# A change to a kernel

A Trainium2 kernel in Tile. Each change is traced through the code before it is run; then its result is given, and at the end why.

## The inputs

From the reference program:

~~~python
kernel_name = 'mk_sandwich_d1_jaxref_r4_7a4c79'
_drawn_inputs = setup_inputs
def setup_inputs(seed: int=0):
    np.random.seed(seed)
    _w = jnp.asarray
    def _L0_attn_setup():
        import jax, jax.numpy as jnp
        import numpy as np
        B, N, D = (8, 256, 256)
        H = 16
        HD = D // H
        key = jax.random.key(seed)
        ks = jax.random.split(key, 5)
        s = 0.02
        return {'x': jax.random.normal(ks[0], (B, N, D), dtype=jnp.float32), 'w_attn': jax.random.normal(ks[1], (D, 3 * D), dtype=jnp.float32) * s, 'b_attn': jnp.zeros((3 * D,), dtype=jnp.float32), 'w_proj': jax.random.normal(ks[2], (D, D), dtype=jnp.float32) * s, 'b_proj': jnp.zeros((D,), dtype=jnp.float32)}
    _L0_attn_in = _L0_attn_setup()
    def _L0_ffn_setup():
        import jax, jax.numpy as jnp
        import numpy as np
        D_IN, D_HID = (256, 1024)
        def _ternary(key, shape):
            return jax.random.randint(key, shape, -1, 2).astype(jnp.float32)
        def _tlin(x, w, s):
            return jnp.einsum('bsi,oi->bso', x, w) * s
        key = jax.random.key(seed)
        ks = jax.random.split(key, 12)
        inv = lambda fan: 1.0 / np.sqrt(fan).astype(np.float32)
        return {'x': jax.random.normal(ks[0], (4, 512, D_IN), dtype=jnp.float32), 'w1_w': _ternary(ks[1], (D_HID, D_IN)), 'w1_s': jax.random.uniform(ks[2], (D_HID,), dtype=jnp.float32) * inv(D_IN), 'w2_w': _ternary(ks[3], (D_HID, D_IN)), 'w2_s': jax.random.uniform(ks[4], (D_HID,), dtype=jnp.float32) * inv(D_IN), 'h1_w': _ternary(ks[5], (D_HID, D_HID)), 'h1_s': jax.random.uniform(ks[6], (D_HID,), dtype=jnp.float32) * inv(D_HID), 'h2_w': _ternary(ks[7], (D_HID, D_HID)), 'h2_s': jax.random.uniform(ks[8], (D_HID,), dtype=jnp.float32) * inv(D_HID), 'w3_w': _ternary(ks[9], (D_IN, D_HID)), 'w3_s': jax.random.uniform(ks[10], (D_IN,), dtype=jnp.float32) * inv(D_HID)}
    _L0_ffn_in = _L0_ffn_setup()
    _d = {'L0_attn_x': _L0_attn_in['x'], 'L0_attn_w_attn': _L0_attn_in['w_attn'], 'L0_attn_b_attn': _L0_attn_in['b_attn'], 'L0_attn_w_proj': _L0_attn_in['w_proj'], 'L0_attn_b_proj': _L0_attn_in['b_proj'], 'L0_ffn_w1_w': _L0_ffn_in['w1_w'], 'L0_ffn_w1_s': _L0_ffn_in['w1_s'], 'L0_ffn_w2_w': _L0_ffn_in['w2_w'], 'L0_ffn_w2_s': _L0_ffn_in['w2_s'], 'L0_ffn_h1_w': _L0_ffn_in['h1_w'], 'L0_ffn_h1_s': _L0_ffn_in['h1_s'], 'L0_ffn_h2_w': _L0_ffn_in['h2_w'], 'L0_ffn_h2_s': _L0_ffn_in['h2_s'], 'L0_ffn_w3_w': _L0_ffn_in['w3_w'], 'L0_ffn_w3_s': _L0_ffn_in['w3_s']}
    _x0 = _d['L0_attn_x']
    _d['L0_attn_x'] = jax.random.normal(jax.random.fold_in(jax.random.key(seed), 1), (1, 4096, 256), dtype=_x0.dtype)
    del _x0
    return _d
def setup_inputs(seed=0):
    import zlib
    import numpy as np
    out = dict(_drawn_inputs(seed))
    spreads = {'L0_attn_b_attn': (0.0, 0.1), 'L0_attn_b_proj': (0.0, 0.1)}
    factors = {}
    for name, (base, spread) in spreads.items():
        noise = np.random.default_rng([zlib.crc32(name.encode()), seed]).standard_normal(out[name].shape)
        drawn = base * np.exp(spread * noise) if base else spread * noise
        out[name] = jnp.asarray(drawn.astype(out[name].dtype))
    for name, factor in factors.items():
        out[name] = (out[name] * factor).astype(out[name].dtype)
    return out
~~~

## The kernel

This version passes the check below. Parts that the changes do not touch are left out, as marked.

~~~python
from collections import deque
from contextlib import ExitStack
from itertools import chain, cycle
import concourse.bass as bass
import concourse.tile as tile
from concourse import mybir
from concourse._compat import with_exitstack
from concourse.masks import make_identity
F32 = mybir.dt.float32
F32R = mybir.dt.float32r
AF = mybir.ActivationFunctionType
ALU = mybir.AluOpType
AX = mybir.AxisListType
PSUM = bass.MemoryType.PSUM
P = 128
QB = 512
NT = QB // P
NEG = -1.0e30
EPS = 1e-5
LAG = 2
EARLY = 2
LEAD = 3
class Background:
    BESIDE, PE, ACT, HEAD = "beside", "pe", "act", "head"
    def __init__(self, beside=lambda: None):
        self.work = deque()
        self.beside = beside
    def piece(self, gen):
        done = next(gen, False)
        while done == self.BESIDE:
            self.beside()
            done = next(gen, False)
        return done
    def add(self, name, gen, size, products=0):
        self.work.append([name, gen, size, True, products])
    def run(self, job):
        job[2] = max(job[2] - 1, 0)
        job[4] -= job[3] == self.PE
        job[3] = self.piece(job[1])
        if job[3] is False:
            self.work.remove(job)
        return job[3] is not False
    def step(self):
        while self.work:
            if self.run(self.work[0]):
                return
    def pace(self, left):
        for _ in range(-(-sum(size for _, _, size, *_ in self.work) // left)):
            self.step()
    def beat(self, slack, places):
        crowded = sum(job[4] for job in self.work) > places
        acts = min(slack + 1, 3) if slack else int(crowded)
        for job in list(self.work):
            first = job is self.work[0]
            if job[3] == self.ACT:
                while acts and job[3] == self.ACT:
                    acts -= 1
                    self.run(job)
            elif job[3] == self.PE:
                if first and (slack or crowded):
                    self.run(job)
            elif first or job[3] != self.HEAD:
                self.run(job)
    def finish(self, name=None):
        while self.work and (name is None or any(w[0] == name for w in self.work)):
            self.step()
@with_exitstack
def sandwich_kernel(
    ctx: ExitStack,
    tc: tile.TileContext,
# ... lines 71 to 86 left out
):
    nc = tc.nc
    S, D = x.shape
    F = w1.shape[1]
    H = 16
    HD = D // H
    HW = 32
    VW = HD + 1
    G = H // 4
    NB = S // QB
    DC = D // P
    FC = F // P
    SCALE = HD ** -0.5
    const = ctx.enter_context(tc.tile_pool(name="const", bufs=1))
    lent = []
    xpool = ctx.enter_context(tc.tile_pool(name="xpool", bufs=3))
    scratch = ctx.enter_context(
        tc.tile_pool(name="scratch", bufs=1, space=bass.MemoryType.DRAM)
    )
    stat = ctx.enter_context(tc.tile_pool(name="stat", bufs=3))
    def rows(src, j):
        return src[j * QB : (j + 1) * QB, :].rearrange("(t p) d -> p t d", p=P)
    def load_block(j, src=x):
        t = xpool.tile([P, NT, D], F32, tag="x", name=f"x{j}")
        nc.sync.dma_start(out=t, in_=rows(src, j))
        return t
    x1 = [
        scratch.tile([QB, D], F32, tag=f"x1_{j}", name=f"x1_{j}") for j in range(NB)
    ]
    xb = {j: load_block(j) for j in range(2)}
    flag = ctx.enter_context(tc.tile_pool(name="flag", bufs=1)).tile(
# ... lines 118 to 120 left out
    rounded = {
        key: scratch.tile(list(src.shape), F32, tag=f"r_{key}", name=f"r_{key}")
        for key, src in sources.items()
    }
    ident = const.tile([P, P], F32, tag="ident", name="ident")
    make_identity(nc, ident)
    neghalf = const.tile([P, NT], F32, tag="neghalf", name="neghalf")
    nc.gpsimd.memset(neghalf, -0.5)
    def layernorm_stats(src, mv, t):
        st = stat.tile([P, nc.vector.BN_STATS_DIM], F32, tag="bn", name="bn")
        nc.vector.bn_stats(st, src)
        nc.vector.bn_aggr(mv[:, t, :], st)
    def mean_of(src, mv, t):
        lent.append(True)
        junk = const.tile([P, D], F32, tag="junk", name="junk")
        nc.scalar.activation(
            junk, src, AF.Identity, scale=-1.0 / D, accum_out=mv[:, t, 0:1]
        )
    def spread_of(src, mv, t):
        lent.append(True)
        junk = const.tile([P, D], F32, tag="junk", name="junk")
        nc.scalar.activation(
            junk, src, AF.Square, bias=mv[:, t, 0:1], accum_out=mv[:, t, 1:2]
        )
    def rstd_of(mv):
        ve = stat.tile([P, NT], F32, tag="ve", name="ve")
        nc.gpsimd.tensor_scalar(ve, mv[:, :, 1], 1.0 / D, EPS, ALU.mult, ALU.add)
        rstd = stat.tile([P, NT], F32, tag="rstd", name="rstd")
        nc.gpsimd.tensor_tensor(rstd, ve, neghalf, ALU.pow)
        return rstd
    def shift_and_scale(dst, src, mv, rstd, t, engine):
        engine.tensor_scalar(
            dst, src, mv[:, t, 0:1], rstd[:, t : t + 1], ALU.add, ALU.mult
        )
    def layernorm_rstd(mv):
        n = mv.shape[1]
        ve = stat.tile([P, n], F32, tag=f"ve{n}", name="ve")
        nc.vector.tensor_scalar_add(ve, mv[:, :, 1], EPS)
        rstd = stat.tile([P, n], F32, tag=f"rstd{n}", name="rstd")
        nc.gpsimd.tensor_tensor(rstd, ve, neghalf[:, 0:n], ALU.pow)
        return rstd
    def normalize(dst, src, mv, rstd, t, engine=nc.vector):
        engine.tensor_scalar(
            dst, src, mv[:, t, 0:1], rstd[:, t : t + 1], ALU.subtract, ALU.mult
        )
    pieces = ctx.enter_context(tc.tile_pool(name="pieces", bufs=1))
    def piece(tag, name, dtype=F32):
        return pieces.tile([P, QB], dtype, tag=tag, name=name)
    def weight_pieces(key, tags):
        return {
            (c, o): piece(tag, f"{key}_{c}_{o}", F32R) for (c, o), tag in tags.items()
        }
    spare = [f"{t}{i}" for t in ("wqk", "full", "hi", "lo") for i in range(2)]
    TAGS = {key: {(c, o): spare.pop(0) for c in range(DC) for o in range(2)} for key in ("w1", "w2")}
    for key, at in (("h1", 0), ("h2", FC)):
        TAGS[key] = {(c, o): f"k{at + c}_{o}" for o in range(2) for c in range(FC)}
    def load_pieces(src, tiles):
        for (c, o), t in tiles.items():
            nc.sync.dma_start(
                out=t.bitcast(F32), in_=src[c * P : (c + 1) * P, o * QB : (o + 1) * QB]
            )
    wp = const.tile([P, DC, D], F32, tag="wp", name="wp")
    bp = const.tile([P, D], F32, tag="bp", name="bp")
    weighed = [scratch.tile([G, P, QB], F32, tag=f"av_{j}", name=f"avd_{j}") for j in range(NB)]
    inverse = [scratch.tile([H, QB], F32, tag=f"inv_{j}", name=f"invd_{j}") for j in range(NB)]
    PREP, PROJECT, NORM = 26, 28, 12
    def project(j, room):
        last = j == NB - 1
        xj = room.block(j)
        nc.sync.dma_start(out=xj, in_=rows(x, j))
        sums = stat.tile([P, H * QB // P], F32, tag="sums", name=f"sums_{j}")
        heads = weighed[j].rearrange("g (h e) n -> (g h) e n", e=HW)
        nc.sync.dma_start(out=sums, in_=heads[:, HD, :].rearrange("h (a n) -> h a n", a=8))
        for _ in range(5 if 1 < j < NB - 1 else 3):
# ... lines 195 to 206 left out
        for _ in range(4):
            yield True
        for c in range(DC):
            nc.gpsimd.tensor_tensor(oT[:, c, :], oT[:, c, :], inv[:, c, :], ALU.mult)
            yield True
        yield True
        yield Background.PE
        y = room.tokens(j)
        mv = stat.tile([P, NT, 2], F32, tag="mv", name=f"mvy_{j}")
        for half in range(0, NT, 2):
            ps = room.bank(f"py_{j}_{half}").rearrange("p (t f) -> p t f", t=2)
            for t in range(2):
                yield Background.BESIDE
                for c in range(DC):
                    nc.tensor.matmul(
                        ps[:, t, :],
                        lhsT=oT[:, c, (half + t) * P : (half + t + 1) * P],
                        rhs=wp[:, c, :],
                        start=(c == 0),
                        stop=(c == DC - 1),
                    )
            if last:
                nc.vector.tensor_tensor(
                    y[:, half : half + 2, :],
                    ps,
                    bp[:, None, :].to_broadcast([P, 2, D]),
                    ALU.add,
                )
                for t in range(half, half + 2):
                    layernorm_stats(y[:, t, :], mv, t)
            else:
                lent.append(True)
                nc.scalar.copy(y[:, half : half + 2, :], ps)
                nc.gpsimd.tensor_tensor(
                    y[:, half : half + 2, :],
                    y[:, half : half + 2, :],
                    bp[:, None, :].to_broadcast([P, 2, D]),
                    ALU.add,
                )
            yield Background.PE if half < NT - 2 else Background.ACT
        if not last:
            for t in range(NT):
                mean_of(y[:, t, :], mv, t)
                yield Background.ACT
                spread_of(y[:, t, :], mv, t)
                yield Background.ACT if t < NT - 1 else True
        rstd = (layernorm_rstd if last else rstd_of)(mv)
        for t in range(NT):
            (normalize if last else shift_and_scale)(
                y[:, t, :], y[:, t, :], mv, rstd, t, nc.gpsimd
            )
            nc.gpsimd.tensor_tensor(y[:, t, :], y[:, t, :], xj[:, t, :], ALU.add)
            yield True
        nc.sync.dma_start(out=rows(x1[j], 0), in_=y)
        yield True
    def norm_block(j, room, done, early=None):
        if early is None:
            xb[j] = load_block(0, x1[j])
            for _ in range(3):
                yield True
        else:
            xb[j] = early
        xj = xb[j]
        mv = stat.tile([P, NT, 2], F32, tag="mv", name=f"mvf_{j}")
        for t in range(NT):
            layernorm_stats(xj[:, t, :], mv, t)
            yield True
        rstd = layernorm_rstd(mv)
        xh = room.tokens(j)
        for t in range(NT):
            normalize(xh[:, t, :], xj[:, t, :], mv, rstd, t)
        yield True
        if early is not None:
            yield True
        pts = [room.bank(f"ptf_{j}_{c}") for c in range(DC)]
# ... lines 282 to 288 left out
    ALL_ENGINES = {
        mybir.EngineType.PE,
        mybir.EngineType.Pool,
        mybir.EngineType.DVE,
# ... lines 293 to 295 left out
    def load_scale(pool, src, tag):
        s = pool.tile([P, FC], F32, tag=tag, name=tag)
        nc.gpsimd.dma_start(out=s, in_=src.rearrange("(c p) -> p c", p=P))
        return s
    s1 = load_scale(const, w1_s, "s1")
    s2 = load_scale(const, w2_s, "s2")
    sh1 = load_scale(const, h1_s, "sh1")
    sh2 = load_scale(const, h2_s, "sh2")
    xT0 = []
    with ExitStack() as actx:
        aw = actx.enter_context(tc.tile_pool(name="aw", bufs=1))
        kv = actx.enter_context(tc.tile_pool(name="kv", bufs=1))
        wk2 = actx.enter_context(tc.tile_pool(name="wk2", bufs=2))
        wk1 = actx.enter_context(tc.tile_pool(name="wk1", bufs=1))
        qp = actx.enter_context(tc.tile_pool(name="qp", bufs=3))
        ep = actx.enter_context(tc.tile_pool(name="ep", bufs=5))
        ps_s = actx.enter_context(tc.tile_pool(name="ps_s", bufs=2, space=PSUM))
        ps_av = actx.enter_context(tc.tile_pool(name="ps_av", bufs=1, space=PSUM))
        ps_m = actx.enter_context(tc.tile_pool(name="ps_m", bufs=3, space=PSUM))
        def bank(name):
            return ps_m.tile([P, 512], F32, tag="m", name=name)
        def two_banks(name):
            return ps_s.tile([P, 2, QB], F32, tag="s", name=name)
        class Room:
            def bank(self, name):
                return two_banks(name)[:, 0, :]
            def block(self, j):
                return xpool.tile([P, NT, D], F32, tag="x", name=f"x{j}")
            def features(self, j):
                return [wk1.tile([P, DC, QB], F32, tag=t, name=f"{t}o_{j}") for t in ("o", "T")]
            def tokens(self, j):
                return wk1.tile([P, NT, D], F32, tag="y", name=f"y_{j}")
# ... lines 328 to 330 left out
        wv = aw.tile([P, DC, D], F32, tag="wv", name="wv")
# ... lines 332 to 334 left out
        bv = aw.tile([P, DC], F32, tag="bv", name="bv")
        nc.scalar.dma_start(out=bv, in_=b_attn[2 * D : 3 * D].rearrange("(c p) -> p c", p=P))
        bqk = aw.tile([P, 2 * DC], F32, tag="bqk", name="bqk")
        nc.scalar.dma_start(out=bqk, in_=b_attn[0 : 2 * D].rearrange("(s p) -> p s", p=P))
        nc.vector.tensor_scalar(bqk[:, 0:DC], bqk[:, 0:DC], SCALE, None, ALU.mult)
        two = aw.tile([P, 2], F32, tag="two", name="two")
        nc.vector.tensor_reduce(
            two,
            ident.rearrange("p (i pr e) -> p pr i e", i=2, pr=2)[:, :, :, 0:2],
            AX.XY,
            ALU.add,
        )
        identr = aw.tile([P, P], F32R, tag="identr", name="identr")
        nc.vector.tensor_copy(identr, ident)
        ones = [aw.tile([P, P], F32R, tag=f"ones{pr}", name=f"ones{pr}") for pr in range(2)]
# ... lines 350 to 353 left out
        mask = aw.tile([P, QB], F32, tag="mask", name="mask")
# ... lines 355 to 365 left out
        halves_of = {
            (s, j): scratch.tile([H, 2, 2, HD, QB], F32, tag=f"{s}_{j}", name=f"{s}_{j}")
            for s in "kq"
            for j in range(NB)
        }
        def features(j, s, c, engine):
            i = "qk".index(s)
            ps = two_banks(f"p{s}_{j}_{c}")[:, 0, :]
# ... lines 374 to 395 left out
            for half, part in enumerate((hi, lo)):
                for d in range(2):
                    at = (d, half) if i else (half, d)
                    nc.sync.dma_start(
                        out=halves_of[s, j][8 * c : 8 * (c + 1), at[0], at[1]], in_=part
                    )
        def load_rows(tag, name, key, j, h):
            t = (piece if key == "k" else query)(tag, name, F32R)
            nc.sync.dma_start(
                out=t.bitcast(F32),
                in_=halves_of[key, j][h : h + 2].rearrange("h a b d n -> (h a b d) n"),
            )
            return t
        def query(tag, name, dtype):
            return qp.tile([P, QB], dtype, tag=tag, name=name)
        def queries(j, g):
            qT[j, g] = [
                load_rows(f"q{pr}", f"q{pr}_{j}_{g}", "q", j, 4 * g + 2 * pr) for pr in range(2)
            ]
        chunks = [(n, c) for n in range(G * NB) for c in range(n // G + 1)]
        RING = 2 * NB
        kT, asked = {}, [0]
        def keys(n, c):
            for pr in range(2):
                kT[n, c, pr] = load_rows(
                    f"k{asked[0] % RING}_{pr}", f"k{n}_{c}_{pr}", "k", c, 4 * (n % G) + 2 * pr
                )
            asked[0] += 1
        def ask(n, kt):
            while asked[0] < len(chunks) and chunks[asked[0]][0] <= n + 2:
                if asked[0] >= RING and chunks[asked[0] - RING] >= (n, (kt - 1) // NT):
                    return
                if n >= 2 * G and kt % 2:
                    return
                keys(*chunks[asked[0]])
                if n >= 2 * G:
                    return
        xTs = {}
        def prep(j, engine=nc.gpsimd):
            xj = xb[j] if j in xb else load_block(j)
            for _ in range(2):
                yield True
            yield Background.ACT
            mv = stat.tile([P, NT, 2], F32, tag="mv", name=f"mv_{j}")
            ahead = j < 2
            for t in range(NT):
                if ahead:
                    layernorm_stats(xj[:, t, :], mv, t)
                else:
                    mean_of(xj[:, t, :], mv, t)
                    yield Background.ACT
                    spread_of(xj[:, t, :], mv, t)
                yield Background.ACT if t < NT - 1 else True
            v_j = kv.tile([P, NT, H * VW + HD], F32, tag=f"v{j}", name=f"v{j}")
            vb.append(v_j)
            nc.gpsimd.memset(v_j[:, :, H * VW :], 0.0)
            v_heads = v_j[:, :, 0 : H * VW].rearrange("p t (h e) -> p t h e", e=VW)
            nc.gpsimd.memset(v_heads[:, :, :, HD:VW], 1.0)
            rstd = (layernorm_rstd if ahead else rstd_of)(mv)
            for t in range(NT):
                (normalize if ahead else shift_and_scale)(
                    xj[:, t, :], xj[:, t, :], mv, rstd, t, engine
                )
                yield True
            for _ in range(2):
                yield True
            yield Background.PE
            xT = xTs[j] = wk1.tile([P, DC, QB], F32, tag="T", name=f"xT_{j}")
            ps = two_banks(f"pt_{j}")
            for c in range(DC):
                for t in range(NT):
                    nc.tensor.transpose(
                        ps[:, c, t * P : (t + 1) * P], xj[:, t, c * P : (c + 1) * P], ident
                    )
            lent.append(True)
            nc.scalar.copy(xT, ps)
            yield Background.PE
            for s in "kq":
                for c in range(DC):
                    yield from features(j, s, c, engine)
                    yield Background.PE
            for half in range(0, NT, 2):
                ps = two_banks(f"pv_{j}_{half}")[:, 0, :].rearrange("p (t f) -> p t f", t=2)
                for t in range(2):
                    yield Background.BESIDE
                    for c in range(DC):
                        nc.tensor.matmul(
                            ps[:, t, :],
                            lhsT=xT[:, c, (half + t) * P : (half + t + 1) * P],
                            rhs=wv[:, c, :],
                            start=(c == 0),
                            stop=(c == DC - 1),
                        )
                lent.append(True)
                nc.scalar.copy(
                    v_heads[:, half : half + 2, :, 0:HD],
                    ps.rearrange("p t (h d) -> p t h d", d=HD),
                )
                yield Background.PE if half < NT - 2 else True
        def maxima(j, g):
            mcol = mcols[g % 2]
            neg = stat.tile([P, NT, 4], F32, tag="neg", name=f"neg_{j}_{g}")
            for t in range(NT):
                mx = stat.tile([P, 4, NB], F32, tag="mx", name=f"mx_{j}_{g}_{t}")
                for c in range(j + 1):
                    n = QB if c < j else (t + 1) * P
                    yield [(j, g, t, c, pr, n, mx, neg, mcol) for pr in (1, 0)]
        class MaxUnit:
            def __init__(self, j, g, t, c, pr, n, mx, neg, mcol):
                self.at = j, g, t, c, pr
                self.n, self.mx, self.neg, self.mcol = n, mx, neg, mcol
                self.ps = {h: bank(f"pm_{j}_{g}_{t}_{c}_{h}") for h in (2 * pr, 2 * pr + 1)}
                self.diagonal = c == j
            def products(self):
                j, g, t, c, pr = self.at
                n = self.n
                for i, ps in enumerate(self.ps.values()):
                    r = slice(i * P // 2, (i + 1) * P // 2)
                    nc.tensor.matmul(
                        ps[:, 0:n],
                        lhsT=qT[j, g][pr][r, t * P : (t + 1) * P],
                        rhs=kT[G * j + g, c, pr][r, 0:n],
                        start=True,
                        stop=True,
                    )
            def finish(self, hold=False):
                j, g, t, c, pr = self.at
                n = self.n
                heads = list(self.ps.items())
                if hold:
                    h, ps = heads.pop(0)
                    held = const.tile(
                        [P, QB], F32, tag=f"xT0{'hl'[c % 2]}", name=f"held_{j}_{g}_{t}_{c}"
                    )
                    nc.scalar.copy(held[:, 0:n], ps[:, 0:n])
                    heads.append((h, held))
                for h, ps in heads:
                    if not self.diagonal and hold and ps is held:
                        nc.vector.tensor_scalar(
                            held[:, 0:n],
                            held[:, 0:n],
                            -3.0e38,
                            None,
                            ALU.max,
                            ALU.max,
                            accum_out=self.mx[:, h, c : c + 1],
                        )
                        continue
                    if not self.diagonal:
                        nc.vector.tensor_reduce(
                            self.mx[:, h, c : c + 1], ps[:, 0:n], AX.X, ALU.max
                        )
                        continue
                    nc.vector.tensor_tensor_reduce(
                        out=ps[:, 0:n],
                        in0=ps[:, 0:n],
                        in1=mask[:, QB - n : QB],
                        scale=1.0,
                        scalar=-3.0e38,
                        op0=ALU.add,
                        op1=ALU.max,
                        accum_out=self.mx[:, h, c : c + 1],
                    )
                if not (self.diagonal and pr == 0):
                    return False
                neg, mcol = self.neg, self.mcol
                nc.vector.tensor_reduce(
                    neg[:, t, :], self.mx[:, :, 0 : j + 1], AX.X, ALU.max, negate=True
                )
                if t < NT - 1:
                    return False
                high = stat.tile([P, NT, 4], F32R, tag="high", name=f"high_{j}_{g}")
                nc.vector.tensor_copy(high, neg)
                col = mcol.rearrange("p t (i pr e) -> p t pr i e", i=2, pr=2)
                by_pair = [a.rearrange("p t (pr i) -> p t pr i", pr=2) for a in (neg, high)]
                nc.vector.tensor_copy(col[:, :, :, :, 0], by_pair[1])
                nc.vector.tensor_tensor(col[:, :, :, :, 1], *by_pair, ALU.subtract)
                return True
            def to_rows(self):
# ... lines 575 to 584 left out
                mrow = wk2.tile([P, QB], F32R, tag="mrow", name=f"mrow_{j}_{g}")
# ... lines 586 to 588 left out
        class ScoreUnit:
            def __init__(self, j, g, kt, pr, alone=False):
                self.at = j, g, kt, pr
                c, tt = divmod(kt, NT)
                self.k = kT[G * j + g, c, pr][:, tt * P : (tt + 1) * P]
                self.diagonal = c == j
                self.q0 = tt * P if self.diagonal else 0
                name = f"s_{j}_{g}_{kt}_{pr}"
                if alone:
                    self.ps = [bank(f"{name}_{i}") for i in range(2)]
                else:
                    both = ps_s.tile([P, 2, QB], F32, tag="s", name=name)
                    self.ps = [both[:, i, :] for i in range(2)]
                self.sources = [p[:, None, :] for p in self.ps] if alone else [both]
            def products(self):
                j, g, kt, pr = self.at
                for m in range(2):
                    for i in range(2):
                        r = slice(i * P // 2, (i + 1) * P // 2)
                        nc.tensor.matmul(
                            self.ps[i][:, self.q0 :],
                            lhsT=(self.k, ones[pr])[m][r, :],
                            rhs=(qT[j, g][pr], mT[j, g])[m][r, self.q0 :],
                            start=(m == 0),
                            stop=(m == 1),
                        )
            def finish(self):
                j, g, kt, pr = self.at
                q0 = self.q0
                e = ep.tile([P, 2, QB], F32, tag="e", name=f"e_{j}_{g}_{kt}_{pr}")
                at = 0
                for ps in self.sources:
                    n = ps.shape[1]
                    nc.scalar.activation(e[:, at : at + n, q0:], ps[:, :, q0:], AF.Exp)
                    at += n
                if self.diagonal:
                    at = e[:, :, q0 : q0 + P]
                    nc.gpsimd.affine_select(
                        out=at,
                        in_=at,
                        compare_op=ALU.is_ge,
                        fill=0.0,
                        base=0,
                        pattern=[[0, 2], [1, P]],
                        channel_multiplier=-1,
                    )
                return e
        class Values:
            def __init__(self):
                self.queue = deque()
                self.av = None
            def add(self, j, g, kt, q0, es, now):
                self.queue.append((now + LAG, j, g, kt, q0, es))
            def step(self, now):
                if not self.queue or self.queue[0][0] > now:
                    return
                _, j, g, kt, q0, es = self.queue.popleft()
                last = NT * (j + 1) - 1
                if self.av is None:
                    self.av = ps_av.tile([P, QB], F32, tag="av", name=f"av_{j}_{g}")
                for h in range(4):
                    o = (4 * g + h) * VW
                    nc.tensor.matmul(
                        self.av[h * HW : (h + 1) * HW, q0:],
                        lhsT=vb[kt // NT][:, kt % NT, o : o + HW],
                        rhs=es[h // 2][:, h % 2, q0:],
                        start=(kt == 0),
                        stop=(kt == last),
                    )
                if kt == last:
                    av_sb = wk1.tile([P, QB], F32, tag="av_sb", name=f"av_sb_{j}_{g}")
                    lent.append(True)
                    nc.scalar.copy(av_sb, self.av)
                    self.av = None
                    nc.sync.dma_start(out=weighed[j][g], in_=av_sb)
                    if g == G - 1 and j < NB - 1:
                        bg.add(("project", j), project(j, room), PROJECT, 2)
        mcols = [aw.tile([P, NT, P], F32R, tag=f"mcol{i}", name=f"mcol{i}") for i in range(2)]
        for mcol in mcols:
            nc.gpsimd.memset(mcol.bitcast(F32), 0.0)
        PW = 256
        fit = aw.tile([P, PW], F32, tag="fit", name="fit")
        nc.gpsimd.memset(fit, 1.0)
        def halve_weights():
            places = [
                (key, (slice(c * P, (c + 1) * P), slice(o, o + PW)))
# ... lines 675 to 679 left out
            def load(key, at):
                w = wk2.tile([P, PW], F32, tag="wc", name="wc")
                nc.sync.dma_start(out=w, in_=sources[key][at])
                loaded.append(w)
            def store():
                key, at, hi = done.popleft()
                nc.sync.dma_start(out=rounded[key][at], in_=hi.bitcast(F32))
            load(*places[0])
            yield True
            for n, (key, at) in enumerate(places):
                if done:
                    store()
                if n + 1 < len(places):
                    load(*places[n + 1])
                w = loaded.popleft()
                hi = wk2.tile([P, PW], F32R, tag="wh", name="wh")
                nc.gpsimd.tensor_copy(hi, w)
                nc.gpsimd.tensor_tensor(w, w, hi, ALU.subtract)
                nc.gpsimd.tensor_scalar(w, w, 0.0, None, ALU.is_equal)
                nc.gpsimd.tensor_tensor(fit, fit, w, ALU.mult)
                done.append((key, at, hi))
                yield True
            store()
        def count_low():
            col = stat.tile([P, 1], F32, tag="col", name="col")
            nc.vector.tensor_reduce(col, fit, AX.X, ALU.add)
            ps = two_banks("pcol")[:, 0, :]
            nc.tensor.transpose(ps[0:1, 0:P], col, ident)
            total = stat.tile([1, 1], F32, tag="total", name="total")
            nc.vector.tensor_reduce(total, ps[0:1, 0:P], AX.X, ALU.add)
            nc.vector.tensor_scalar(flag, total, float(P * PW), None, ALU.is_lt)
        bg = Background(lambda: unit_beside())
        halving = halve_weights()
        actx.enter_context(tc.manual_schedule(engines=ALL_ENGINES))
        room = Room()
        def first_features(pts):
            xT0.extend(
                const.tile([P, DC, QB], F32R, tag=f"xT0{p}", name=f"xT0{p}") for p in "hl"
            )
            for c in range(DC):
                hi, lo = (t[:, c, :] for t in xT0)
                nc.scalar.copy(hi, pts[c])
                nc.vector.tensor_tensor(lo, pts[c], hi, ALU.subtract)
        items = [(j, g) for j in range(NB) for g in range(G)]
        count = [NT * (j + 1) for j, g in items]
        first = [sum(count[:n]) for n in range(len(items) + 1)]
        stream = (pair for item in items for pair in maxima(*item))
        rows_due = deque()
        def issue(unit, **how):
            unit.products()
            done = unit.finish(**how)
            if done is True:
                rows_due.append((now + 4, unit))
            return done
        def rows_of(limit):
            while rows_due and rows_due[0][0] <= limit:
                rows_due.popleft()[1].to_rows()
        ahead, begun_pair, item = [], [], (0, 0)
        def unit_beside():
            j, g = item
            if not begun_pair and 1 <= j < NB - 1 and g < G - 1 and len(ahead) < NT:
                begun_pair.extend(next(stream))
                ahead.append(1)
            if begun_pair:
                issue(MaxUnit(*begun_pair.pop(0)))
        values = Values()
        W = {}
        alone = cycle((False, False, True))
        issued = now = 0
        ps = two_banks("pb")[:, 0, 0:D]
        for c in range(DC):
# ... lines 751 to 756 left out
            )
        nc.vector.tensor_tensor(bp, bp, ps, ALU.add)
        for j in range(2):
            work = prep(j, (nc.vector, nc.gpsimd)[j])
            while bg.piece(work) is not False:
                pass
            if j == 0:
# ... lines 764 to 771 left out
        for n, (j, g) in enumerate(items):
# ... lines 773 to 790 left out
            if g == G - 1:
                issued += len(ahead)
                ahead.clear()
            begun = issued
            goal = min(first[min(n + 2, len(items))] + LEAD, first[-1])
            for kt in range(count[n]):
                ask(n, kt)
                if (g, kt) == (0, 2) and j + 2 < NB:
                    bg.add(("prep", j + 2), prep(j + 2), PREP, 7)
                due = begun + (goal - begun) * (kt + 1) // count[n] - issued
                pairs = [next(stream) for _ in range(due)]
                issued += due
                es = []
                if pairs:
                    unit = MaxUnit(*pairs[0][0])
                    issue(unit, hold=not (lent or xT0) and unit.n > QB // 2 and kt <= NT * j)
                    lent.clear()
                es = [
                    issue(ScoreUnit(j, g, kt, pr, not pairs and next(alone)))
                    for pr in range(2)
                ]
# ... lines 812 to 817 left out
                now += 2
                values.add(j, g, kt, max(kt - NT * j, 0) * P, es, now - 1)
                rows_of(now)
                if j < EARLY:
                    bg.pace(count[n] - kt + count[n] * max(G - 2 - g, 0))
                else:
                    past = max(kt - NT * j, 0)
                    bg.beat(past, (NT - 1) * (G + 1 - g) - past)
                if j > 0 and kt % 4 == 2 and kt < NT * j:
                    next(halving, None)
            rows_of(now + 2)
            if n == len(items) - 2:
                count_low()
        while values.queue:
            values.step(now)
            now += 1
        bg.finish()
    def feed_forward(halves):
        parts = 2 if halves else 1
        with ExitStack() as fctx:
            fw = fctx.enter_context(tc.tile_pool(name="fw", bufs=1))
            f1 = fctx.enter_context(tc.tile_pool(name="f1", bufs=1))
            f2 = fctx.enter_context(tc.tile_pool(name="f2", bufs=2))
            hp = fctx.enter_context(tc.tile_pool(name="hp", bufs=2 if halves else 3))
            ps_f = fctx.enter_context(tc.tile_pool(name="ps_f", bufs=6, space=PSUM))
            ps_t = fctx.enter_context(tc.tile_pool(name="ps_t", bufs=2, space=PSUM))
            fctx.enter_context(tc.manual_schedule(engines=ALL_ENGINES))
            def single(ap):
                return ap.bitcast(F32R) if halves else ap
            class Room:
                def bank(self, name):
                    return ps_t.tile([P, QB], F32, tag="t", name=f"{name}_{parts}")
                def block(self, j):
                    return f1.tile([P, NT, D], F32, tag="yf", name=f"x{j}_{parts}")
                def features(self, j):
                    return [
                        t for i in range(parts, 3) for t in activations(DC, f"oi{i}_{parts}")
                    ]
                def tokens(self, j):
                    return f1.tile([P, NT, D], F32, tag="y", name=f"yn_{j}_{parts}")
            s3 = fw.tile([P, D], F32, tag="s3", name=f"s3_{parts}")
            nc.gpsimd.dma_start(out=s3, in_=w3_s.partition_broadcast(P))
            w3_r = fw.tile([P, FC, D], F32R, tag="w3", name=f"w3_{parts}")
            w3_sb = w3_r.bitcast(F32)
            room, bg = Room(), Background()
            if halves:
                tiles = {**W, "h2": weight_pieces("h2", TAGS["h2"])}
# ... lines 865 to 868 left out
            def weights(key, oc, kc):
                if halves:
                    at = slice(oc % 4 * P, (oc % 4 + 1) * P)
                    return [tiles[key][c, oc // 4][:, at] for c in range(kc)]
                w = f2.tile([P, FC, P], F32, tag="raw", name=f"{key}_{oc}")
                src = sources[key][:, oc * P : (oc + 1) * P]
                nc.sync.dma_start(out=w[:, 0:kc, :], in_=src.rearrange("(c p) f -> p c f", p=P))
                return [w[:, c, :] for c in range(kc)]
            def activations(n, name):
                return [
                    (f1 if halves and n == DC else hp).tile(
                        [P, n, QB], F32, tag=f"h{n}{p}", name=f"{name}{p}"
                    )
                    for p in "hl"[:parts]
                ]
            def settle(dst, c, full):
                if halves:
                    hi, lo = (single(d[:, c, :]) for d in dst)
                    nc.vector.tensor_copy(hi, full)
                    nc.vector.tensor_tensor(lo, full, hi, ALU.subtract)
            def chunk(dst, c, name):
                if not halves:
                    return dst[0][:, c, :]
                return f2.tile([P, QB], F32, tag="full", name=name)
            xTs = {}
            def keep_features(j):
                def done(pts):
                    xT = xTs[j] = activations(DC, f"xTf{parts}_{j}")
                    for c in range(DC):
                        nc.scalar.copy(single(xT[0][:, c, :]), pts[c])
                        if halves:
                            nc.vector.tensor_tensor(
                                single(xT[1][:, c, :]),
                                pts[c],
                                single(xT[0][:, c, :]),
                                ALU.subtract,
                            )
                return done
            def linear(key, ocs, src, kc, name, late=0):
                banks = [ps_f.tile([P, QB], F32, tag="f", name=f"{name}_{oc}") for oc in ocs]
# ... lines 909 to 926 left out
            due = []
            def leave(j, y, mv, ts, rstd):
                for i, t in enumerate(range(ts.start, ts.stop)):
                    nc.vector.tensor_scalar(
# ... lines 931 to 942 left out
            for j in range(NB):
# ... lines 944 to 949 left out
                for oc in range(FC):
                    za, = linear("w1", [oc], xT, DC, f"za{parts}_{j}")
                    zb, = linear("w2", [oc], xT, DC, f"zb{parts}_{j}")
                    sl = f2.tile([P, QB], F32, tag="sl", name=f"sl{parts}_{j}_{oc}")
# ... lines 954 to 981 left out
                y = f1.tile([P, NT, D], F32, tag="yf", name=f"yf{parts}_{j}")
                mv = stat.tile([P, NT, 2], F32, tag="mv", name=f"mvo{parts}_{j}")
                def outputs(ts, late=0):
                    banks = {t: ps_f.tile([P, QB], F32, tag="f", name=f"pyf{parts}_{j}_{t}") for t in ts}
# ... lines 986 to 1013 left out
def kernel(**inputs):
# ... lines 1015 to 1017 left out
    def given(name):
        return np.asarray(inputs["L0_" + name])
# ... lines 1020 to 1032 left out
    args = [
        nc.dram_tensor(k, v.shape, mybir.dt.from_np(v.dtype), kind="ExternalInput").ap()
        for k, v in arrays.items()
    ]
    args.append(nc.dram_tensor("out_0_dram", x.shape[-2:], F32, kind="ExternalOutput").ap())
# ... lines 1038 to 1042 left out
~~~

## The check

Each version is built for the chip and then run in the instruction-level simulator with its race detector on. The run must end, and the outputs must be finite and agree with the reference within bounds. A version can fail by a data race, a semaphore race, a deadlock, NaN or inf, wrong values, a read of memory that it has not written, or a refusal by the build. The simulator fills memory that was never written with NaN and refuses most reads of bytes that still belong to an earlier tile. Tile gives a tile its slot at its first write; tiles of one tag take their slots in the order in which the code first writes them, while other ready work may be reordered; a deadlock over slots is found when the kernel is built.

## Change 1, to the kernel above

~~~diff
--- before.py
+++ after.py
@@ -13,6 +13,7 @@
 AX = mybir.AxisListType
 PSUM = bass.MemoryType.PSUM
 P = 128
+TB = 32
 QB = 512
 NT = QB // P
 NEG = -1.0e30
@@ -21,7 +22,7 @@
 EARLY = 2
 LEAD = 3
 class Background:
-    BESIDE, PE, ACT, HEAD = "beside", "pe", "act", "head"
+    BESIDE, PE, POOL, HEAD = "beside", "pe", "pool", "head"
     def __init__(self, beside=lambda: None):
         self.work = deque()
         self.beside = beside
@@ -49,18 +50,20 @@
             self.step()
     def beat(self, slack, places):
         crowded = sum(job[4] for job in self.work) > places
-        acts = min(slack + 1, 3) if slack else int(crowded)
+        pools = not slack
+        clear = True
         for job in list(self.work):
-            first = job is self.work[0]
-            if job[3] == self.ACT:
-                while acts and job[3] == self.ACT:
-                    acts -= 1
+            if job[3] == self.POOL:
+                if pools:
+                    pools = False
                     self.run(job)
             elif job[3] == self.PE:
-                if first and (slack or crowded):
+                if clear and (slack or crowded):
                     self.run(job)
-            elif first or job[3] != self.HEAD:
+                    slack = crowded = 0
+            elif clear or job[3] != self.HEAD:
                 self.run(job)
+            clear = clear and not job[4]
     def finish(self, name=None):
         while self.work and (name is None or any(w[0] == name for w in self.work)):
             self.step()
@@ -130,28 +133,47 @@
         st = stat.tile([P, nc.vector.BN_STATS_DIM], F32, tag="bn", name="bn")
         nc.vector.bn_stats(st, src)
         nc.vector.bn_aggr(mv[:, t, :], st)
-    def mean_of(src, mv, t):
-        lent.append(True)
-        junk = const.tile([P, D], F32, tag="junk", name="junk")
-        nc.scalar.activation(
-            junk, src, AF.Identity, scale=-1.0 / D, accum_out=mv[:, t, 0:1]
-        )
-    def spread_of(src, mv, t):
-        lent.append(True)
-        junk = const.tile([P, D], F32, tag="junk", name="junk")
-        nc.scalar.activation(
-            junk, src, AF.Square, bias=mv[:, t, 0:1], accum_out=mv[:, t, 1:2]
-        )
+    def sum_of(work, n):
+        while n > TB:
+            n //= 2
+            nc.gpsimd.tensor_tensor(
+                work[:, :, 0:n], work[:, :, 0:n], work[:, :, n : 2 * n], ALU.add
+            )
+    def spread(src, mv):
+        for at in range(0, NT, 2):
+            two = src[:, at : at + 2, :]
+            work = stat.tile([P, 2, D], F32, tag="work", bufs=1, name="work")
+            nc.gpsimd.tensor_tensor(
+                work[:, :, 0 : D // 2], two[:, :, 0 : D // 2], two[:, :, D // 2 :], ALU.add
+            )
+            sum_of(work, D // 2)
+            yield Background.POOL
+            nc.vector.tensor_reduce(
+                mv[:, at : at + 2, 0], work[:, :, 0:TB], AX.X, ALU.add, negate=True
+            )
+            nc.gpsimd.tensor_scalar(
+                mv[:, at : at + 2, 0], mv[:, at : at + 2, 0], 1.0 / D, None, ALU.mult
+            )
+            for t in range(at, at + 2):
+                nc.gpsimd.tensor_scalar(
+                    src[:, t, :], src[:, t, :], mv[:, t, 0:1], None, ALU.add
+                )
+            yield Background.POOL
+            nc.gpsimd.tensor_tensor(work, two, two, ALU.mult)
+            yield Background.POOL
+            sum_of(work, D)
+            yield Background.POOL
+            nc.vector.tensor_reduce(
+                mv[:, at : at + 2, 1], work[:, :, 0:TB], AX.X, ALU.add
+            )
     def rstd_of(mv):
         ve = stat.tile([P, NT], F32, tag="ve", name="ve")
         nc.gpsimd.tensor_scalar(ve, mv[:, :, 1], 1.0 / D, EPS, ALU.mult, ALU.add)
         rstd = stat.tile([P, NT], F32, tag="rstd", name="rstd")
         nc.gpsimd.tensor_tensor(rstd, ve, neghalf, ALU.pow)
         return rstd
-    def shift_and_scale(dst, src, mv, rstd, t, engine):
-        engine.tensor_scalar(
-            dst, src, mv[:, t, 0:1], rstd[:, t : t + 1], ALU.add, ALU.mult
-        )
+    def scale(dst, src, mv, rstd, t, engine):
+        engine.tensor_scalar(dst, src, rstd[:, t : t + 1], None, ALU.mult)
     def layernorm_rstd(mv):
         n = mv.shape[1]
         ve = stat.tile([P, n], F32, tag=f"ve{n}", name="ve")
@@ -243,16 +265,12 @@
                     bp[:, None, :].to_broadcast([P, 2, D]),
                     ALU.add,
                 )
-            yield Background.PE if half < NT - 2 else Background.ACT
+            yield Background.PE if half < NT - 2 else Background.POOL
         if not last:
-            for t in range(NT):
-                mean_of(y[:, t, :], mv, t)
-                yield Background.ACT
-                spread_of(y[:, t, :], mv, t)
-                yield Background.ACT if t < NT - 1 else True
+            yield from spread(y, mv)
         rstd = (layernorm_rstd if last else rstd_of)(mv)
         for t in range(NT):
-            (normalize if last else shift_and_scale)(
+            (normalize if last else scale)(
                 y[:, t, :], y[:, t, :], mv, rstd, t, nc.gpsimd
             )
             nc.gpsimd.tensor_tensor(y[:, t, :], y[:, t, :], xj[:, t, :], ALU.add)
@@ -435,17 +453,15 @@
             xj = xb[j] if j in xb else load_block(j)
             for _ in range(2):
                 yield True
-            yield Background.ACT
+            yield Background.POOL
             mv = stat.tile([P, NT, 2], F32, tag="mv", name=f"mv_{j}")
             ahead = j < 2
-            for t in range(NT):
-                if ahead:
+            if ahead:
+                for t in range(NT):
                     layernorm_stats(xj[:, t, :], mv, t)
-                else:
-                    mean_of(xj[:, t, :], mv, t)
-                    yield Background.ACT
-                    spread_of(xj[:, t, :], mv, t)
-                yield Background.ACT if t < NT - 1 else True
+                    yield True
+            else:
+                yield from spread(xj, mv)
             v_j = kv.tile([P, NT, H * VW + HD], F32, tag=f"v{j}", name=f"v{j}")
             vb.append(v_j)
             nc.gpsimd.memset(v_j[:, :, H * VW :], 0.0)
@@ -453,7 +469,7 @@
             nc.gpsimd.memset(v_heads[:, :, :, HD:VW], 1.0)
             rstd = (layernorm_rstd if ahead else rstd_of)(mv)
             for t in range(NT):
-                (normalize if ahead else shift_and_scale)(
+                (normalize if ahead else scale)(
                     xj[:, t, :], xj[:, t, :], mv, rstd, t, engine
                 )
                 yield True
@@ -663,9 +679,8 @@
                     nc.sync.dma_start(out=weighed[j][g], in_=av_sb)
                     if g == G - 1 and j < NB - 1:
                         bg.add(("project", j), project(j, room), PROJECT, 2)
-        mcols = [aw.tile([P, NT, P], F32R, tag=f"mcol{i}", name=f"mcol{i}") for i in range(2)]
-        for mcol in mcols:
-            nc.gpsimd.memset(mcol.bitcast(F32), 0.0)
+        mcols = 2 * [aw.tile([P, NT, P], F32R, tag="mcol", name="mcol")]
+        nc.gpsimd.memset(mcols[0].bitcast(F32), 0.0)
         PW = 256
         fit = aw.tile([P, PW], F32, tag="fit", name="fit")
         nc.gpsimd.memset(fit, 1.0)
@@ -695,6 +710,7 @@
                 hi = wk2.tile([P, PW], F32R, tag="wh", name="wh")
                 nc.gpsimd.tensor_copy(hi, w)
                 nc.gpsimd.tensor_tensor(w, w, hi, ALU.subtract)
+                yield True
                 nc.gpsimd.tensor_scalar(w, w, 0.0, None, ALU.is_equal)
                 nc.gpsimd.tensor_tensor(fit, fit, w, ALU.mult)
                 done.append((key, at, hi))
@@ -823,7 +839,7 @@
                 else:
                     past = max(kt - NT * j, 0)
                     bg.beat(past, (NT - 1) * (G + 1 - g) - past)
-                if j > 0 and kt % 4 == 2 and kt < NT * j:
+                if j > 0 and kt % 2 == 0 and kt < NT * j:
                     next(halving, None)
             rows_of(now + 2)
             if n == len(items) - 2:
~~~

### Trace

1. The diff, hunk by hunk.
 - `TB = 32`. The state `ACT` becomes `POOL`. `beat` allows one `POOL` run per call, none with slack, and one `PE` run; `clear` replaces `first`.
 - `mean_of` and `spread_of` (tag `junk`) give way to `sum_of` and the generator `spread`, with tile `work` [P,2,256], tag `work`, `bufs=1` in `stat`. `shift_and_scale` becomes `scale`.
 - `project` and `prep` use `yield from spread(...)`.
 - `mcols` holds one tile twice.
 - `halve_weights` yields once more per place, and `next(halving)` runs at `kt % 2 == 0`.

2. Arithmetic of `spread`. The first add leaves 128 sums; `sum_of(work, 128)` runs n=64 and n=32. The reduce over 32 gives minus the sum, times 1/256 gives minus the mean, and src becomes centred. The squares go 256→128→64→32. `rstd_of` multiplies by 1/D and adds EPS; `scale` then needs no shift. The output 0:n and second input n:2n are disjoint. All operands are SBUF, and every Pool operand stays in its own partitions, so each Q7 core reads what it wrote. Values are right.

3. Space. `junk` frees 1 KiB and one mcol 2 KiB; `work` takes 2 KiB. While the attention pools are open, the total shrinks.

4. Does the single `mcol` lose a group's maxima? `finish` writes it at the group's last unit, and `rows_due.append((now + 4, unit))` releases `to_rows` at the end of the following kt. Even with `unit_beside` taking 4 pairs ahead, the next j=1 group has 4 pairs left at about one per kt. For j=0, a start of 4 issued pairs gives ends at 8 (n=0, kt=2) and 12 (n=1, kt=0), with `rows_of` at kt=3 between. The same columns are rewritten each time, so the single memset suffices. The start count lies in left-out lines, but the margin holds for 4 and for 7.

5. Halving. Before item 30 ends, the old calls were 112-7=105 and the new are 224-14=210. With N places the old need is about N+2 and the new 2N+2. Any N that fit before fits now, and each place is reached no later. `w` is still held across the new yield with `wc` at two slots.

6. `hold` now happens more often, since `spread` appends nothing to `lent`. `held` is written and last read within one `finish`, so its slot is free for the next tile of tag `xT0h` or `xT0l`.

7. Tag `T`. Prep's `xT` is allocated from a `PE` state, which needs `clear`, so the project ahead has no products left and its features are read. Prep has seven runs from `PE` (transposes, four features, two value halves), matching `PREP`'s 7 products. No overlap follows.

8. Tag `work`, one slot, two generators. Within a half, the tile's life spans four `POOL` yields, and its last read is the `tensor_reduce` after the fourth. Can another job allocate `work` in that window? `beat` gives the one pool run to the earliest listed job, not to the job that holds the tile. Project(j-1) stands ahead of prep(j+2) whenever it is added before kt=2. If the project turns `POOL` while the prep is mid-life, it takes the slot. For j<2, `pace` runs only `work[0]`, so nothing interleaves.

9. Prep's timing for j≥2: added at kt=2; yields True at kt 2 and 3, and `POOL` at kt=4. Spread pieces run at kt 5, 6, 7, 8 for the first half, then 9, 10, 11, 12 for the second, leaving the final reduce for kt=13.
 - j=2: slack at kt 9, 10, 11 pauses it; it ends at g=1, kt=4.
 - j=3: `past` is 1, 2, 3 at kt 13, 14, 15, so `pools = not slack` is False and the final reduce stays unissued until g=1, kt=0.
 - j=4, 5: slack starts at kt 17 or later, so the reduce goes at kt=13.

10. Project's timing. The yields in the left-out lines 195 to 206 cannot be read. Size constants help: old prep had 2+1+8+4+2+1+1+4+2=25 yields plus a final run, exactly `PREP = 26`. Old project with three leading waits has 26 printed yields plus a final run, 27 against `PROJECT = 28`, so one hidden yield fits. For j=3, project(2) has five waits, one hidden, 4+2+1, then `PE` as its 14th yield.

11. When is project(2) added? The last value entry is put in with `now - 1` and `LAG = 2`, thus ready at the second time slot of the next kt. The calling lines are left out; a step at `now + 1` pops it at kt=0. Its 14th yield then falls at kt=13. kt=14 has slack 2: first half, `PE`. kt=15 has slack 3: second half, `POOL`.

12. Does a left-over prep(4) hold it back? In j=2, project(1) reaches `PE` at kt=11, runs products at g=1 kt 9 and 10, and prep(4) takes kt 11, then three each in g=2 and g=3: seven in all. `crowded` stays false (9 against 12, 6 against 9, 3 against 6). Prep(4) has no products at j=3, so `clear` is true for project(2).

13. At j=3, g=1, kt=0 both jobs are `POOL`. Project(2), listed first, runs and writes a new `work`. Its slot still belongs to prep(5)'s tile, whose last reader is issued only after project(2)'s spread pieces. With all engines in `manual_schedule`, Pool waits for a Vector reduce that stands behind Vector reduces of project's own tile: a cycle. Were the project added one kt later, only one half would fit before g=1 and the prep would finish first.

14. Forecast. Arithmetic, `mcol`, halving and space close. The `work` slot is guarded by nothing but timing, and the counts place the collision at j=3, subject to one hidden yield and the hidden step call. A slot deadlock, found when the kernel is built, is the likelier outcome, with real doubt.

Verdict before the run: it deadlocks (chance of passing: 42 in 100).

### Result

The version deadlocked.

~~~text
DeadlockException: Deadlock detected!
Tile work_5454 (needed by I-5455, InstTensorTensor from kernel.py::146) is waiting for a slot of tag 'work' (without tag= or offset=, a tile's tag is its name) of pool 'stat' (bufs=1); all of that tag's slots are held by work_5143.
Tile wc_5532 (needed by I-5533, InstDMACopy from kernel.py::697) is waiting for a slot of tag 'wc' (without tag= or offset=, a tile's tag is its name) of pool 'wk2' (bufs=2); all of that tag's slots are held by wc_5033, wc_5185.
Tile pm_3_2_1_3_1_5520 (needed by I-5522, InstMatmult from kernel.py::530) is waiting for a slot of tag 'm' of pool 'ps_m' (bufs=3); all of that tag's slots are held by pm_3_2_1_3_0_5519, pm_3_2_1_3_2_5499, pm_3_2_1_3_3_5500.
If the tiles on a line above must be live at the same time, raise bufs= for their tag or give some of them another tag.
  line 1054, in kernel: with tile.TileContext(nc) as tc:
~~~

## Trying a fix

Steps 8 and 13 of the trace found this fault. `work_5454`, needed by I-5455 at line 146, the first add of `spread`, finds the single slot of `work` held by `work_5143`. `wc_5532` and `pm_3_2_1_3_1_5520` likely wait behind it. A repair must keep one job inside `spread` at a time.

~~~diff
--- before.py
+++ after.py
@@ -27,4 +27,5 @@
         self.work = deque()
         self.beside = beside
+        self.holder = None
     def piece(self, gen):
         done = next(gen, False)
@@ -38,5 +39,8 @@
         job[2] = max(job[2] - 1, 0)
         job[4] -= job[3] == self.PE
+        pooled = job[3] == self.POOL
         job[3] = self.piece(job[1])
+        if pooled:
+            self.holder = job if job[3] == self.POOL else None
         if job[3] is False:
             self.work.remove(job)
@@ -44,5 +48,5 @@
     def step(self):
         while self.work:
-            if self.run(self.work[0]):
+            if self.run(self.holder or self.work[0]):
                 return
     def pace(self, left):
@@ -55,5 +59,5 @@
         for job in list(self.work):
             if job[3] == self.POOL:
-                if pools:
+                if pools and (self.holder is None or self.holder is job):
                     pools = False
                     self.run(job)
~~~

A job that resumes from `POOL` and yields `POOL` again stays holder until its last reduce is issued. Both `beat` and `step` respect it, so no second `work` is written before the first one's readers, and no space is added. A waiting job may start up to nine `POOL` runs later. Tag `T` is still guarded by `clear`. The remaining risk is a later slot or order fault that this deadlock hid, perhaps in left-out lines. Chance of passing: 82 in 100.

The patched version passed the check.

The run confirms that keeping the tile's holder first removes the deadlock, though not which jobs collided; it was not run on a chip. The patch cures the fault and gives up interleaving two jobs' `spread` pieces. "must keep one job inside `spread`" is too strong: a separate tile for each job would also keep them apart, if SBUF has room for it. "up to nine `POOL` runs" should be eight, since a job becomes holder after its first of nine.

## Why change 1 failed

The deciding rule, from the message and Tile's slot rule: a tile's last use must be issuable before the tile that takes over its slot is first written, and with one slot that is the next tile of its tag. Before the change the scratch of `mean_of` and `spread_of` was `junk`, written within one call and read by nothing, so no tile of that tag had to outlive a yield.

On a chip. The build stops while the instructions are being ordered, so no program exists and nothing reaches a chip.

The trace in hindsight. The forecast was right. Steps 8 and 13 decide the case and hold.

Steps 10 and 11 rested on left-out lines: one hidden yield and the place of the `values.step` call. The message settles that a `work` collision occurs. Its maxima wait fits the meeting that step 13 places at j=3, g=1, kt=0, but does not name the jobs. Steps 3 to 7 raised no second fault: the patched version keeps the single `mcol` and the denser halving calls, and passes.

To carry over. When the engines' order is fixed, a generator-run job keeps a `bufs=1` tile across yields and another job can take the same tag, find each beat at which the holder is paused and check whether the other job can write its tile before the holder's last read is issued.
